# A change to a kernel

A Trainium2 kernel in raw Bass. Each change is traced through the code before it is run; then its result is given, and at the end why.

## The inputs

The reference program's inputs, by name, type and shape:

~~~text
x: float32 [6250, 256]
src: int32 [200000]
dst: int32 [200000]
L0_gnn_W_P_w: float32 [256, 128]
L0_gnn_W_P_b: float32 [128]
L0_gnn_W_pos: float32 [1, 128]
L0_gnn_q1: float32 [128, 128]
L0_gnn_k1: float32 [128, 128]
L0_gnn_v1: float32 [128, 128]
L0_gnn_ln1_s: float32 [128]
L0_gnn_ln1_b: float32 [128]
L0_gnn_q2: float32 [128, 128]
L0_gnn_k2: float32 [128, 128]
L0_gnn_v2: float32 [128, 128]
L0_gnn_ln2_s: float32 [128]
L0_gnn_ln2_b: float32 [128]
L0_gnn_inv_w: float32 [128, 256]
L0_gnn_inv_b: float32 [256]
L0_mix_w_norm1: float32 [256]
L0_mix_w_qkv: float32 [256, 768]
L0_mix_w_out: float32 [256, 256]
L0_mix_b_out: float32 [256]
L0_mix_w_norm2: float32 [256]
L0_ffn_W_gat: float32 [256, 16]
L0_ffn_att_src: float32 [4, 4]
L0_ffn_att_dst: float32 [4, 4]
L0_ffn_b_gat: float32 [16]
L0_ffn_ln_gamma: float32 [16]
L0_ffn_ln_beta: float32 [16]
L0_ffn_W1: float32 [4, 256, 512]
L0_ffn_b1: float32 [4, 512]
L0_ffn_W2: float32 [4, 512, 256]
L0_ffn_b2: float32 [4, 256]
L0_ffn_edge_index: int32 [2, 131072]
~~~

## The kernel

This version passes the check below. Parts that the changes do not touch are left out, as marked.

~~~python
import math
from contextlib import ExitStack, contextmanager
import numpy as np
import concourse.bass as bass
from concourse import mybir
ALU = mybir.AluOpType
ACT = mybir.ActivationFunctionType
AX = mybir.AxisListType.X
AXY = mybir.AxisListType.XY
F32 = mybir.dt.float32
BF16 = mybir.dt.bfloat16
F16 = mybir.dt.float16
I32 = mybir.dt.int32
LANES = 128
PAIR = 2
NODE_TILE = 125
WIDTH = 20
BLOCK = 2 * WIDTH
BUCKETS = 50
RUN = 16
SPANS = 3
SLOTS_F = SPANS * RUN
OWN = 8192
# ... lines 24 to 27 left out
class Chain:
    def __init__(self, eng, sem):
        self.eng, self.sem, self.n = eng, sem, 0
# ... lines 31 to 41 left out
class Graph:
    def __init__(self, nc, name, key, other, edges, parts, nodes):
        self.name, self.key, self.other = name, key, other
        self.parts, self.full = parts, edges // parts
        self.rest = edges - parts * self.full
        self.cols = self.full + (self.rest > 0)
        self.tiles, self.nodes = nodes // NODE_TILE, nodes
        assert self.tiles == BUCKETS
        self.blocks = -(-self.cols // BLOCK)
        self.groups = 2 * self.blocks
        self.width = self.blocks * BLOCK
        self.room = RUN - 1 + PAIR * LANES - 1
        bound = (edges + self.tiles * self.room) // (PAIR * LANES)
        self.pairs = bound + bound % 2
        self.edge_tiles = PAIR * self.pairs
        self.chunks = -(-(self.edge_tiles + SLOTS_F) // LANES)
        self.table = nc.dram_tensor(f"{name}_table", [LANES * LANES * self.chunks], F32, kind="Internal").ap()
        self.loc_rows = nc.dram_tensor(f"{name}_loc_rows", [LANES * LANES * self.chunks], BF16, kind="Internal").ap()
        self.pair_tile = nc.dram_tensor(f"{name}_pair_tile", [self.pairs], I32, kind="Internal").ap()
        self.bases = nc.dram_tensor(f"{name}_bases", [self.groups, 2, BUCKETS * WIDTH], F16, kind="Internal").ap()
# ... lines 62 to 70 left out
NODES = 6250
BLANK_STEP = 15
def constants(nc, ctx):
    def sb(name, shape, dt=F32):
        return ctx.enter_context(nc.sbuf_tensor(name, shape, dt))
# ... lines 76 to 116 left out
def sort_constants(nc, st, kept, pairs, graphs):
    def sb(name, shape, dt=F32):
        return kept.enter_context(nc.sbuf_tensor(f"sort_{name}", shape, dt, side="right"))
# ... lines 120 to 122 left out
    s.low_no = sb("low_no", [LANES, LANES, BLOCK], F16)
# ... lines 124 to 130 left out
    s.prev, s.same, s.before = (sb(n, [LANES, GROUPS]) for n in ("prev", "same", "before"))
# ... lines 132 to 173 left out
def sort_edges(nc, c, s, g):
    p, n, blocks = g.parts, g.groups, g.blocks
    rows = SPANS * LANES
    with ExitStack() as st:
        def sb(name, shape, dt=F32):
            return st.enter_context(nc.sbuf_tensor(f"{g.name}_{name}", shape, dt))
# ... lines 180 to 204 left out
        place_i, low_i, span_i, slot_i = (sb(x, [p, 2, BLOCK], I32) for x in ("place_i", "low_i", "span_i", "slot_i"))
        low, slot = sb("low", [p, 2, BLOCK], F16), sb("slot", [p, 2, BLOCK], F16)
        hot_low = sb("hot_low", [p, 2, LANES, BLOCK], F16)
        hot_slot = sb("hot_slot", [p, SLOTS_F, BLOCK], F16)
        moves = sb("moves", [p, 2, 2, SLOTS_F, BLOCK], F16)
        records = sb("records", [LANES, 2, SLOTS_F])
# ... lines 211 to 213 left out
        base_in = st.enter_context(semaphores(nc, [f"{g.name}_base_in{h}" for h in range(2)]))
# ... lines 215 to 218 left out
        def _(sp):
# ... lines 220 to 225 left out
            sp.dma_start(g.table.rearrange("(p q l) -> p q l", p=LANES, l=LANES),
                         s.zeros[:].unsqueeze(1).broadcast_to([LANES, g.chunks, LANES])).then_inc(m["cleared"], 16)
# ... lines 228 to 237 left out
            for k in range(blocks):
                wait(sp, m["ranked"], 2 * (k - 1))
                sp.dma_start(hot[p:p + 2, k % 2].rearrange("d g b w -> d g (b w)"),
                             g.bases[2 * k:2 * k + 2].rearrange("g d n -> d g n"))\
                    .then_inc(base_in[k % 2], 16)
# ... lines 243 to 245 left out
        def one_hot(dve, k, done):
            wait(dve, m["counted"] if done == k else m["ranked"], k - 1 if done == k else 2 * (k - 1))
            dve.tensor_tensor(hot[0:p, k % 2], s.bucket_no[0:p].unsqueeze(1).broadcast_to([p, 2, BUCKETS, WIDTH]),
                              bucket[:, 2 * k:2 * k + 2].unsqueeze(2).broadcast_to([p, 2, BUCKETS, WIDTH]),
                              ALU.is_equal).then_inc(m["one_hots"], 1)
        @block.vector
        def _(dve):
# ... lines 253 to 344 left out
            for i in range(blocks + 3):
                j, q = i % 2, (i - 1) % 2
                if i < blocks:
                    for h in range(2):
                        dve.wait_ge(m["ranked"], 2 * i + h + 1)
                        ranks = ps_rank[h][0:p].rearrange("p (a x) -> p a x", a=2)[:, :, 0:HALF * WIDTH]
                        dve.tensor_reduce(place_i[:, j, h * WIDTH:(h + 1) * WIDTH],
                                          ranks.rearrange("p a (b w) -> p w a b", w=WIDTH), AXY, ALU.max)\
                            .then_inc(m["reduced"], 1)
                    dve.wait_ge(m["reduced"], 2 * i + 2)
                    wait(dve, m["low16"], i - 1)
                    dve.tensor_scalar(low_i[:, j], place_i[:, j], 4, LANES - 1, ALU.arith_shift_right, ALU.bitwise_and)\
                        .then_inc(m["low"], 1)
# ... lines 358 to 360 left out
                    dve.scalar_tensor_tensor(out=slot_i[:, j], in0=place_i[:, j], scalar=RUN - 1, in1=span_i[:, j],
                                             op0=ALU.bitwise_and, op1=ALU.bitwise_or).then_inc(m["slot"], 1)
                if 0 <= i - 1 < blocks:
                    wait(dve, m["permuted"], i - 2)
# ... lines 365 to 371 left out
                if 0 <= i - 3 < blocks:
                    k = i - 3
                    dve.wait_ge(m["permuted"], k + 1)
                    wait(dve, moved, 16 * SPANS * (k - 1))
                    dve.tensor_reduce(records[:, k % 2], ps_perm[k % 2][:, 0:2 * SLOTS_F]
                                      .rearrange("r (d f) -> r f d", d=2), AX, ALU.add).then_inc(m["records"], 1)
# ... lines 378 to 384 left out
        def _(act):
            for k in range(blocks):
                act.wait_ge(m["low"], k + 1)
                wait(act, m["hot"], k - 1)
                act.copy(low[:, k % 2], low_i[:, k % 2]).then_inc(m["low16"], 1)
                act.wait_ge(m["slot"], k + 1)
                act.copy(slot[:, k % 2], slot_i[:, k % 2]).then_inc(m["slot16"], 1)
        @block.tensor
        def _(pe):
# ... lines 394 to 423 left out
            def permute(k):
                pe.wait_ge(m["hot"], k + 1)
                wait(pe, m["records"], k - 1)
# ... lines 427 to 429 left out
                ins.then_inc(m["permuted"], 1)
            for k in range(blocks):
                pe.wait_ge(m["one_hots"], blocks + k + 1)
                pe.wait_ge(base_in[k % 2], 16 * (k // 2 + 1))
                for h in range(2):
                    wait(pe, m["reduced"], 2 * (k - 1) + h + 1)
# ... lines 436 to 439 left out
                    ins.then_inc(m["ranked"], 1)
# ... lines 441 to 445 left out
        def _(pool):
# ... lines 447 to 449 left out
            for k in range(blocks):
                pool.wait_ge(m["records"], k + 1)
                wait(pool, moved, 16 * SPANS * k)
                for a in range(SPANS):
                    at_row = k * SPANS + a
                    pool.indirect_dma_start(flat, bass.IndirectOffsetOnAxis(ap=dest_sb[:, at_row:at_row + 1], axis=0),
                                            records[:, k % 2, a * RUN:(a + 1) * RUN], None).then_inc(moved, 16)
# ... lines 457 to 465 left out
def unpack(nc, st, c, g, also=None, loc_type=BF16, sign=1.0):
# ... lines 467 to 522 left out
def wait(eng, sem, value):
    if not isinstance(value, int) or value > 0:
        eng.wait_ge(sem, value)
def pipeline(eng, total, slots, parts):
    lags = [lag for lag, _ in parts]
    def step(round_, offset):
        for lag, part in parts:
            n = offset + lag
            if isinstance(round_, int) and not 0 <= round_ * slots + n < total:
                continue
            part(round_ * slots + n, round_ + n // slots, n % slots)
# ... lines 534 to 542 left out
def edge_steps(eng, total, parts, beside=None, last=0):
    lags = [lag for lag, _ in parts]
    for n in range(-max(lags), max(total - min(lags), last)):
# ... lines 546 to 549 left out
        if beside is not None:
            beside(n)
# ... lines 552 to 558 left out
class TileNumbers:
    def __init__(self, nc, eng, tile_of, g):
        self.nc, self.eng, self.tile_of, self.g = nc, eng, tile_of, g
        self.held = {}
        self.load(0)
    def load(self, first):
# ... lines 565 to 567 left out
        _, values = self.nc.values_load_multi_w_load_instructions(
            self.tile_of[0:1, first:first + count], engines=[self.eng.engine], min_val=0, max_val=self.g.tiles - 1,
            skip_runtime_bounds_check_because="the sort writes numbers of node tiles")
# ... lines 571 to 574 left out
def load_local(sp, g, local, sems, used, beside=None, last=0):
# ... lines 576 to 580 left out
    edge_steps(sp, g.edge_tiles // GROUP, [(0, part)], beside, last)
# ... lines 582 to 593 left out
D = HEADS * HEAD
SUMS = D + HEADS
def attend(nc, c, name, g, qs, kv, acc, beside):
    with ExitStack() as st:
        def sb(n, shape, dt=F32):
            return st.enter_context(nc.sbuf_tensor(f"{name}_{n}", shape, dt))
# ... lines 600 to 609 left out
        tile_of = sb("tile_of", [1, g.pairs], I32)
        ps_q, ps_sum = psum("ps_q"), psum("ps_sum")
        ps_dve = st.enter_context(nc.psum_tensor(f"{name}_ps_dve", [LANES, 512], F32))
        weights = ps_dve[:, LANES:LANES + GROUP * HEADS].rearrange("p (e h) -> p e h", e=GROUP)
        m = sem_set(nc, st, name, ["tiles_in", "gaps", "one_hots", "near_hots", "q_ready", "prods",
                                   "dots", "clips", "exps", "exps_out", "weighted", "summed", "added"])
# ... lines 616 to 622 stand in the diff
        def _(sp):
            sp.dma_start(tile_of[:], g.pair_tile.rearrange("(a n) -> a n", a=1)).then_inc(m["tiles_in"], 16)
            side.sync(sp)
            load_local(sp, g, local, m, m["near_hots"], lambda n: side.load(sp, n), side.last)
            side.finish(sp)
        @block.gpsimd
        def _(pool):
            gather_rows(pool, g, lambda j, e: kv_e[:, j, e, :], kv, m["gathered"], used=m["weighted"])
        @block.tensor
        def _(pe):
            pe.wait_ge(m["tiles_in"], 16)
            numbers = TileNumbers(nc, pe, tile_of, g)
            def fetch_q(k, r, j):
                pe.wait_ge(m["near_hots"], k + 1)
                wait(pe, m["prods"], k - 1)
                for p in range(per):
                    t = numbers.of(k * per + p)
                    for e in range(PAIR * p, PAIR * (p + 1)):
                        ins = pe.matmul(ps_q[j % 2][:, e * D:(e + 1) * D], hot_t[:, j % 2, e * LANES:(e + 1) * LANES],
                                        at(qs, t), start=True, stop=True)
# ... lines 643 to 655 left out
            edge_steps(pe, total, [(-2, add_up), (1, fetch_q)], lambda n: side.tensor(pe, n), side.last)
        @block.scalar
        def _(act):
# ... lines 659 to 673 left out
            edge_steps(act, total, [(1, one_hot), (0, exps), (2, gaps)], lambda n: side.scalar(act, n), side.last)
        @block.vector
        def _(dve):
# ... lines 677 to 685 left out
            def near_hot(k, r, j):
                dve.wait_ge(m["local_in"][j], (r + 1) * 16)
                wait(dve, m["q_ready"], k - 1)
                dve.tensor_scalar(hot_t[:, j % 2, :], local[0:NODE_TILE, j], c.lane_no[0:NODE_TILE, :], None, ALU.is_equal)\
# ... lines 690 to 717 left out
GIN = 256
KC = GIN // LANES
# ... lines 720 to 729 left out
class Keys:
    def __init__(self, nc, c, ins, st, tiles, x_turned, ratio, key_values, key_sums, wkv, zeros, ps_kv, ps_sum):
        def sb(n, shape):
            return st.enter_context(nc.sbuf_tensor(f"keys_{n}", shape, F32))
        self.c, self.ins, self.tiles, self.x_turned, self.ratio = c, ins, tiles, x_turned, ratio
        self.key_values, self.key_sums = key_values, key_sums
        self.wkv, self.w1 = wkv.rearrange("p (c n) -> p c n", c=KC), sb("w1", [LANES, KC])
        self.xT = sb("xT", [LANES, 2, KC, NODE_TILE])
        self.k_raw, self.k_exp, self.k = (sb(n, [NODE_TILE, GIN]) for n in ("k_raw", "k_exp", "k"))
        self.v = sb("v", [NODE_TILE, 2, KC, LANES + 1])
        self.ps_kv, self.zeros, self.ps_sums = ps_kv, zeros, ps_sum[:, 0:KC * (LANES + 1)]
        self.ps_sum = [ps_sum[:, ch * (LANES + 1):(ch + 1) * (LANES + 1)] for ch in range(KC)]
        self.m = sem_set(nc, st, "keys", ["w_in", "w_ready", "kv_ps", "k_copied", "v_copied", "k_min", "k_exped",
                                          "k_ready", "summed", "values"])
        self.x_in = st.enter_context(semaphores(nc, [f"keys_x_in{h}" for h in range(2)]))
        self.last = KEYS_PACE * (tiles - 1) + 11
# ... lines 746 to 749 left out
        m, ins = self.m, self.ins
# ... lines 751 to 809 left out
    def scalar(self, act, n):
        m = self.m
        t = self.tile_at(n, 4)
        if t is not None:
            act.wait_ge(m["kv_ps"], t + 1)
            wait(act, m["k_ready"], t)
            act.activation(self.k_raw[:], self.ps_kv[0:NODE_TILE, 0:GIN], ACT.Identity, scale=at2(self.ratio, t))\
                .then_inc(m["k_copied"], 1)
            wait(act, m["summed"], t - 1)
            act.activation(self.v[:, t % 2, :, 0:LANES],
                           self.ps_kv[0:NODE_TILE, GIN:2 * GIN].rearrange("p (c n) -> p c n", c=KC), ACT.Identity,
                           scale=at2(self.ratio, t)).then_inc(m["v_copied"], 1)
# ... lines 822 to 826 left out
class Placed:
    def __init__(self, nc, c, st, g):
        self.g, self.blocks, self.first, self.moved = g, g.blocks, SCATTER_FIRST, c.moved[g.name]
        self.dest = st.enter_context(nc.sbuf_tensor("placed_dest", [LANES, g.blocks * SPANS], I32))
        self.late = st.enter_context(nc.sbuf_tensor("placed_late", [LANES, g.blocks - SCATTER_FIRST, SLOTS_F], F32))
        self.early = None
    def records(self, k):
        return self.early[:, k] if k < self.first else self.late[:, k - self.first]
    def scatter(self, pool, begin, end):
        flat = self.g.table.rearrange("(n e) -> n e", e=1)
        for k in range(begin, end):
            wait(pool, self.moved, 16 * SPANS * k)
            for a in range(SPANS):
                at_row = k * SPANS + a
                pool.indirect_dma_start(flat, bass.IndirectOffsetOnAxis(ap=self.dest[:, at_row:at_row + 1], axis=0),
                                        self.records(k)[:, a * RUN:(a + 1) * RUN], None).then_inc(self.moved, 16)
    def scattered(self, pool, end):
        pool.wait_ge(self.moved, 16 * SPANS * end)
class Steps:
    def __init__(self, eng, sem):
        self.eng, self.sem, self.n = eng, sem, 0
    def __call__(self, ins):
        ins.then_inc(self.sem, 1)
        self.n = self.n + 1
    def wait(self):
        wait(self.eng, self.sem, self.n)
PREP, COUNT, COUNT_GAP, MID, LOOP, LOOP_PACE, ROUNDS = 6, 15, 30, 75, 158, 9, 4
# ... lines 854 to 860 stand in the diff
        here = 0
        def sb(lanes, shape, dt, at=None):
            nonlocal here
            size = 2 if dt == F16 else 4
            count = math.prod(shape)
            begin = here if at is None else at
            words = -(-count * size // 4)
            if at is None:
                here = here + words
            assert begin + words <= arena.shape[1]
            flat = arena[0:lanes, begin:begin + words]
            flat = (flat if dt == F32 else flat.bitcast(dt))[:, 0:count]
            if len(shape) == 2:
                return flat.rearrange("p (a b) -> p a b", b=shape[1])
            if len(shape) == 3:
                return flat.rearrange("p (a b c) -> p a b c", b=shape[1], c=shape[2])
            return flat
        self.bucket = sb(p, [2 * blocks, WIDTH], F16)
        self.digits = sb(p, [2, blocks, BLOCK], F16)
        self.hot = sb(LANES, [2, BUCKETS, WIDTH], F16)
        self.base16 = sb(n, [2, BUCKETS * WIDTH], F16)
# ... lines 882 to 888 stand in the diff
        shared = here
        placed.early = sb(LANES, [placed.first, SLOTS_F], F32)
        self.hot_low = sb(p, [LANES, BLOCK], F16)
        self.hot_slot = sb(p, [SLOTS_F, BLOCK], F16)
        self.moves = sb(p, [2, SLOTS_F * BLOCK], F16).rearrange("p d (f w) -> p d f w", w=BLOCK)
        here = shared
        self.key, self.other, self.bucket_i, self.record, self.part_i = (sb(p, [g.cols], I32) for _ in range(5))
# ... lines 896 to 898 left out
        self.base_i, self.base_d = (sb(n, [BUCKETS, WIDTH], I32) for _ in range(2))
        self.group_sum, self.shift, self.rows_f, self.tiles_f = (sb(n, [BUCKETS], F32) for _ in range(4))
        self.rows_i, self.tiles_i = (sb(n, [BUCKETS], I32) for _ in range(2))
        self.row0, self.tile0, self.dest = (sb(n, [small], F32) for _ in range(3))
        self.dest_i, self.dest_d = (sb(n, [small], I32) for _ in range(2))
        self.dest_f, self.dest_step = (sb(n, [2, small], F32) for _ in range(2))
        self.past = sb(small, [blocks, SPANS * LANES], F16, at=shared)
        self.m = sem_set(nc, st, "late", ["lists_in", "edges_in", "rest_clear", "steps", "half_hots", "counted", "copied",
                                          "sums_in", "sums", "digits_out", "bases_out", "turn_in", "turned", "dests_in",
                                          "dests", "dest_ready", "owners", "tile_ready", "tiles_out", "cleared",
                                          "base_in", "hots", "ranked", "reduced", "low", "slot", "spread", "permuted", "records"])
        self.last = LOOP + LOOP_PACE * (blocks - 1) + 20
    def block_at(self, n, offset):
        k, late = divmod(n - LOOP - offset, LOOP_PACE)
        return k if late == 0 and 0 <= k < self.g.blocks else None
    def count_at(self, n, offset):
        h, i = divmod(n - COUNT - offset, COUNT_GAP)
        return (h, i) if 0 <= h < 2 and i < self.g.blocks else None
    def sync(self, sp):
        m, g = self.m, self.g
        for to, edges in ((self.key, g.key), (self.other, g.other)):
            deal(sp, to[:, 0:g.full], edges[0:g.parts * g.full].rearrange("(p n) -> p n", p=g.parts), m["lists_in"])
        sp.dma_start(g.table.rearrange("(p q l) -> p q l", p=LANES, l=LANES),
                     self.s.zeros[:].unsqueeze(1).broadcast_to([LANES, g.chunks, LANES])).then_inc(m["cleared"], 16)
        words = BLANK_STEP * g.source.shape[1]
        pieces = 2 * BLANK_STEP
        sp.dma_start(g.source[NODES:NODES + BLANK_STEP * LANES].rearrange("(p k) d -> p (k d)", p=LANES)
                     .rearrange("p (q l) -> p q l", q=pieces),
                     self.s.zeros[:, 0:words // pieces].unsqueeze(1).broadcast_to([LANES, pieces, words // pieces]))\
            .then_inc(m["cleared"], 16)
    def load(self, sp, n):
# ... lines 930 to 943 left out
        if k is not None:
            if k == 0:
                sp.wait_ge(m["bases_out"], 16)
            wait(sp, m["ranked"], ROUNDS * k)
            sp.dma_start(self.hot[g.parts:g.parts + 2].rearrange("d g b w -> d g (b w)"),
                         g.bases[2 * k:2 * k + 2].rearrange("g d n -> d g n")).then_inc(m["base_in"], 16)
# ... lines 950 to 952 left out
    def prepare(self, dve, n):
        m, g, step = self.m, self.g, self.steps
# ... lines 955 to 973 left out
        if n == PREP + 3:
            step.wait()
            step(dve.tensor_scalar(self.part_i, self.other, float(g.nodes - 1), float(OWN), ALU.min, ALU.add))
# ... lines 977 to 995 left out
        m, p, step = self.m, self.g.parts, self.steps
# ... lines 997 to 1013 left out
    def middle(self, dve, n):
        m, g, step = self.m, self.g, self.steps
# ... lines 1016 to 1113 left out
        if n == MID + 41:
            dve.wait_ge(m["dests"], 1)
            dests = self.ps[:, 0:at_half].rearrange("r (k a d) -> r d k a", a=SPANS, d=2)
            step(dve.tensor_tensor(self.low_dest, dests[:, 1],
                                   self.s.row_start[:].unsqueeze(1).broadcast_to([LANES, g.blocks, SPANS]), ALU.add))
            step.wait()
            dve.scalar_tensor_tensor(out=self.placed.dest[:].rearrange("r (k a) -> r k a", a=SPANS), in0=dests[:, 0],
# ... lines 1121 to 1128 left out
    def one_hot(self, dve, k, h):
        p = self.g.parts
        dve.tensor_tensor(self.hot[0:p, h], self.s.low_no[0:p, 0:BUCKETS, 0:WIDTH],
                          self.bucket[:, 2 * k + h].unsqueeze(1).broadcast_to([p, BUCKETS, WIDTH]), ALU.is_equal)\
            .then_inc(self.m["hots"], 1)
    def loop(self, dve, n):
        m, g, step = self.m, self.g, self.steps
        p = g.parts
        k = self.block_at(n, -1)
        if k is not None:
            if k == 0:
                dve.wait_ge(m["counted"], 2 * g.blocks)
            wait(dve, m["ranked"], ROUNDS * k - 2)
            self.one_hot(dve, k, 0)
        k = self.block_at(n, 2)
        if k is not None:
            wait(dve, m["ranked"], ROUNDS * k)
            self.one_hot(dve, k, 1)
        for r in range(ROUNDS):
            k = self.block_at(n, 3 + r)
            if k is not None:
                dve.wait_ge(m["ranked"], ROUNDS * k + r + 1)
                wait(dve, m["slot"], k)
                dve.tensor_reduce(self.place_i[:, r * PART:(r + 1) * PART],
                                  self.ps_rank[r % 2][0:p, 0:BUCKETS * PART].rearrange("p (b w) -> p w b", w=PART),
                                  AX, ALU.max).then_inc(m["reduced"], 1)
        k = self.block_at(n, 7)
        if k is not None:
            dve.wait_ge(m["reduced"], ROUNDS * (k + 1))
            wait(dve, m["spread"], 4 * k)
            dve.tensor_scalar(self.low_i, self.place_i, 4, LANES - 1, ALU.arith_shift_right, ALU.bitwise_and)\
                .then_inc(m["low"], 1)
            step(dve.tensor_scalar(self.span_i, self.place_i, 11, 4, ALU.arith_shift_right, ALU.logical_shift_left))
            step.wait()
            dve.scalar_tensor_tensor(out=self.slot_i, in0=self.place_i, scalar=RUN - 1, in1=self.span_i,
                                     op0=ALU.bitwise_and, op1=ALU.bitwise_or).then_inc(m["slot"], 1)
        for half in range(2):
            k = self.block_at(n, 9 + half)
            if k is not None:
                dve.wait_ge(m["low"], k + 1)
                wait(dve, m["permuted"], k)
                rows = slice(half * LANES // 2, (half + 1) * LANES // 2)
                dve.tensor_tensor(self.hot_low[:, rows], self.s.low_no[0:p, rows],
                                  self.low_i.unsqueeze(1).broadcast_to([p, LANES // 2, BLOCK]), ALU.is_equal)\
                    .then_inc(m["spread"], 1)
        k = self.block_at(n, 11)
        if k is not None:
            dve.wait_ge(m["slot"], k + 1)
            step(dve.tensor_tensor(self.hot_slot, self.s.low_no[0:p, OWN // LANES:OWN // LANES + SLOTS_F],
                                   self.slot_i.unsqueeze(1).broadcast_to([p, SLOTS_F, BLOCK]), ALU.is_equal))
        for d in range(2):
            k = self.block_at(n, 12 + d)
            if k is not None:
                step.wait()
                dve.tensor_tensor(self.moves[:, d], self.hot_slot,
                                  self.digits[:, d, k].unsqueeze(1).broadcast_to([p, SLOTS_F, BLOCK]), ALU.mult)\
                    .then_inc(m["spread"], 1)
        k = self.block_at(n, 18)
        if k is not None:
            dve.wait_ge(m["permuted"], k + 1)
            dve.tensor_reduce(self.placed.records(k), self.ps[:, 0:2 * SLOTS_F].rearrange("r (d f) -> r f d", d=2), AX,
                              ALU.add).then_inc(m["records"], 1)
    def vector(self, dve, n):
# ... lines 1192 to 1198 left out
        if n == self.last - 1:
            dve.wait_ge(self.m["records"], self.g.blocks)
            dve.wait_ge(self.m["dest_ready"], 1)
    def tensor(self, pe, n):
# ... lines 1203 to 1240 left out
            pe.matmul(self.ps[0:1, 0:half], s.ones16[0:BUCKETS, :], self.past_tile[:, half:], start=True, stop=True)\
                .then_inc(m["owners"], 1)
        for r in range(ROUNDS):
            k = self.block_at(n, 2 + r)
            if k is not None:
                h, w = divmod(r * PART, WIDTH)
                if k + r == 0:
                    pe.wait_ge(self.banks_free, KC)
                pe.wait_ge(m["hots"], 2 * k + h + 1)
                pe.wait_ge(m["base_in"], 16 * (k + 1))
                wait(pe, m["reduced"], ROUNDS * k + r - 1)
                pe.matmul(self.ps_rank[r % 2][0:p, 0:BUCKETS * PART].rearrange("p (b w) -> p b w", w=PART),
                          s.rank[0:p + 2, 0:p], self.hot[0:p + 2, h, :, w:w + PART], start=True, stop=True)\
                    .then_inc(m["ranked"], 1)
        for q in range(4):
            k = self.block_at(n, 14 + q)
            if k is not None:
                if q == 0:
                    pe.wait_ge(m["spread"], 4 * (k + 1))
                    wait(pe, m["records"], k)
                    if k == 0:
                        pe.wait_ge(m["tile_ready"], 2)
                for w in range(q * BLOCK // 4, (q + 1) * BLOCK // 4):
                    ins = pe.matmul(self.ps[:, 0:2 * SLOTS_F], self.hot_low[:, :, w], self.moves[:, :, :, w],
                                    start=w == 0, stop=w == BLOCK - 1)
# ... lines 1266 to 1277 stand in the diff
        self.sort.sync(sp)
        self.keys.sync(sp)
    def load(self, sp, n):
        self.keys.load(sp, n)
        self.sort.load(sp, n)
    def finish(self, sp):
        self.sort.finish(sp)
    def vector(self, dve, n):
        self.keys.vector(dve, n)
        self.sort.vector(dve, n)
    def tensor(self, pe, n):
        self.keys.tensor(pe, n)
        self.sort.tensor(pe, n)
    def scalar(self, act, n):
        self.keys.scalar(act, n)
class Mix:
    def __init__(self, nc, c, ins, st, X, x_in, mean, rstd, mean_rstd, mix_rstd, key_values, key_sums):
        def sb(n, shape, dt=F32):
            return st.enter_context(nc.sbuf_tensor(f"mix_{n}", shape, dt))
        def psum(n):
            return st.enter_context(nc.psum_tensor(f"mix_{n}", [LANES, 512], F32))
        self.c, self.ins, self.X, self.tiles, self.two = c, ins, X, X.shape[1], KC * NODE_TILE
        self.mean, self.rstd, self.mean_rstd, self.mix_rstd = mean, rstd, mean_rstd, mix_rstd
        self.key_values, self.key_sums, self.x_in = key_values, key_sums, x_in
        self.wq, self.wo = sb("wq", [LANES, KC, GIN]), sb("wo", [LANES, KC, GIN])
        self.w1 = sb("w1", [LANES, KC])
        self.b, self.w2 = sb("b", [1, GIN]), sb("w2", [NODE_TILE, GIN])
        self.xr = sb("xr", [NODE_TILE, GIN])
        self.xT = sb("xT", [LANES, KC, NODE_TILE])
        self.q_raw, self.q, self.den, self.o = (sb(n, [LANES, self.two]) for n in ("q_raw", "q", "den", "o"))
        self.H = sb("H", [NODE_TILE, MIX_RING, GIN])
        self.square, self.scaled = self.xr, sb("scaled", [NODE_TILE, GIN])
        self.shift = sb("shift", [NODE_TILE, GIN])
        self.ms = sb("ms", [NODE_TILE, self.tiles])
        turned_q, self.ps_o, self.ps_h = (psum(n) for n in ("ps_t_q", "ps_o", "ps_h"))
        self.ps_t, self.ps_q = turned_q[:, 0:self.two], turned_q[:, self.two:2 * self.two]
        self.m = sem_set(nc, st, "mix", ["w_in", "w_ready", "normed", "turned", "turned_sb", "q_ps", "q_copied",
                                         "q_min", "q_exped", "q_ready", "o_ps", "den", "inverse", "o_ready", "h_ps",
                                         "h_base", "h_out", "squared", "stepped", "shifted", "ms", "root", "roots", "scaled",
                                         "finished"])
        self.last = MIX_PACE * (self.tiles - 1) + 21 + MIX_BATCH
# ... lines 1319 to 1325 left out
        m, ins = self.m, self.ins
# ... lines 1327 to 1505 left out
def enter(nc, c, ins, x_in, X, E, qs, kv, acc, mean, rstd, mean_rstd, mix_rstd, ratio, x_turned):
    tiles = X.shape[1]
    chunks = tiles // CHUNK
    early = CHUNK + 4
    with ExitStack() as st:
        def sb(n, shape, dt=F32):
            return st.enter_context(nc.sbuf_tensor(f"enter_{n}", shape, dt))
# ... lines 1513 to 1558 left out
        def _(pool):
            pool.memset(acc[:], 0.0).then_inc(m["cleared"], 1)
            pool.wait_ge(m["cleared"], 1)
        @block.vector
        def _(dve):
# ... lines 1564 to 1580 left out
            def deviation(t):
# ... lines 1582 to 1585 left out
                dve.tensor_tensor(ratio[:, a], ratio[:, a], var[:, a], ALU.mult).then_inc(m["ms_ready"], 1)
            def scales(t):
# ... lines 1588 to 1592 left out
                dve.tensor_tensor(mix_rstd[:, a], ratio[:, a], rstd[:, a], ALU.mult).then_inc(m["scales"], 1)
# ... lines 1594 to 1653 left out
        def _(act):
# ... lines 1655 to 1669 left out
            def copy_kv(t, h):
                act.wait_ge(m["qkv"], t + 1)
                act.copy(qs[:, t], ps_p[0:NODE_TILE, 0:D]).then_inc(m["q_copied"], 1)
# ... lines 1673 to 1691 left out
class Norm:
    def __init__(self, nc, c, name, st, acc, E, scale, shift):
        def sb(n, shape):
            return st.enter_context(nc.sbuf_tensor(f"{name}_{n}", shape, F32))
        self.c, self.acc, self.E, self.scale, self.shift = c, acc, E, scale, shift
        self.s, self.b = sb("s", [NODE_TILE, D]), sb("b", [NODE_TILE, D])
        self.mean, self.var = sb("mean", [NODE_TILE, E.shape[1]]), sb("var", [NODE_TILE, E.shape[1]])
        self.tmp = sb("tmp", [NODE_TILE, CHUNK, D])
        self.m = sem_set(nc, st, name, ["w_in", "var_ready", "root_ready", "normed"])
# ... lines 1701 to 1730 left out
def between(nc, c, ins, acc, E, qs, kv, placed):
    tiles = E.shape[1]
    chunks = tiles // CHUNK
    with ExitStack() as st:
        def sb(n, shape, dt=F32):
            return st.enter_context(nc.sbuf_tensor(f"between_{n}", shape, dt))
# ... lines 1737 to 1760 left out
        def _(pool):
            for i in range(chunks):
                pool.wait_ge(normal.m["normed"], i + 1)
                pool.memset(acc[:, i * CHUNK:(i + 1) * CHUNK], 0.0).then_inc(m["cleared"], 1)
# ... lines 1765 to 1791 left out
        def _(act):
# ... lines 1793 to 1796 left out
            def copy_qkv(t, h):
                act.wait_ge(m["qkv"], t + 1)
                act.copy(qs[:, t], ps_p[h][0:NODE_TILE, 0:D]).then_inc(m["q_copied"], 1)
# ... lines 1800 to 1811 left out
def leave(nc, c, ins, acc, E, X, mean, rstd, row, a_dst, best, table, x_rows, x_turned, layer, rows_stored, placed):
    tiles = E.shape[1]
    chunks = tiles // CHUNK
    with ExitStack() as st:
        def sb(n, shape, dt=F32):
            return st.enter_context(nc.sbuf_tensor(f"leave_{n}", shape, dt))
# ... lines 1818 to 1862 left out
        def _(pe):
# ... lines 1864 to 1874 left out
            def turn_x(t, h):
# ... lines 1876 to 1880 left out
                ins.then_inc(m["x_turned"], 1)
# ... lines 1882 to 1900 left out
        def _(act):
# ... lines 1902 to 1905 left out
            def norm(t, h):
                act.wait_ge(m["stats"], t // CHUNK + 1)
                wait(act, m["x_turned"], t - 1)
                act.activation(xn[:, h, :], X[:, t], ACT.Identity, scale=at2(rstd, t), bias=at2(mean_rstd, t))\
                    .then_inc(m["normed"], 1)
            def copy_x_turned(t, h):
                act.wait_ge(m["x_turned"], t + 1)
# ... lines 1913 to 1973 left out
def neighbour_max(nc, c, g, table, best, src_sb, layer, rows_stored):
    with ExitStack() as st:
        def sb(n, shape, dt=F32):
            return st.enter_context(nc.sbuf_tensor(f"max_{n}", shape, dt))
# ... lines 1978 to 1992 left out
        spread = [m["spread0"], m["spread1"], m["spread2"], m["spread3"]]
# ... lines 1994 to 2011 left out
        def _(pe):
# ... lines 2013 to 2019 left out
            def spread_a(k, r, j):
                pe.wait_ge(m["a_sb"], k + 1)
                for n in range(4):
                    wait(pe, topped[n], k)
                    pe.matmul(ps_b[n][0:NODE_TILE, :], c.pick_head[:, n, :], a_t[:, j % 2, :], start=True, stop=True)\
                        .then_inc(spread[n], 1)
# ... lines 2026 to 2038 left out
        def _(dve):
# ... lines 2040 to 2047 left out
            def tops(k, r, j):
                dve.wait_ge(m["far_ready"], k + 1)
                wait(dve, m["maxed"], 2 * (k - 2) + 2)
                for n in range(4):
                    dve.wait_ge(spread[n], k + 1)
# ... lines 2053 to 2068 left out
    tiles = row.shape[1]
    with ExitStack() as st:
        def sb(n, shape):
            return st.enter_context(nc.sbuf_tensor(f"self_{n}", shape, F32))
# ... lines 2073 to 2100 left out
def neighbour_sum(nc, c, g, src_sb, node_info, gacc, ans):
    pairs = WIDE // PAIR
    with ExitStack() as st:
        def sb(n, shape, dt=F32):
            return st.enter_context(nc.sbuf_tensor(f"gs_{n}", shape, dt))
# ... lines 2106 to 2141 left out
        def _(pool):
            def weigh(k, r, j):
                pool.wait_ge(m["exps"], k + 1)
                pool.tensor_tensor(vals[:, k % 4, :, 0:FE].rearrange("p e (h x) -> p e h x", h=FH),
                                  src_of(k)[:, :, 0:FE].rearrange("p e (h x) -> p e h x", h=FH),
                                  vals[:, k % 4, :, FE:FE + FH].unsqueeze(3)
                                  .broadcast_to([LANES, WIDE, FH, EXPERTS]), ALU.mult).then_inc(m["weighted"], 1)
# ... lines 2149 to 2152 left out
            def low(k, r, j):
# ... lines 2154 to 2209 left out
        def _(dve):
# ... lines 2211 to 2219 left out
            def one_hot(k, r, j):
                wait(dve, m["summed"], (k - 4) + 1)
                dve.tensor_tensor(hot[:, k % 4], node_no[:], g.loc[:, bass.ds(k * WIDE, WIDE)].unsqueeze(2)
                                  .broadcast_to([LANES, WIDE, NODE_TILE]), ALU.is_equal).then_inc(m["one_hots"], 1)
# ... lines 2224 to 2250 left out
    tiles = gacc.shape[1]
    with ExitStack() as st:
        def sb(n, shape):
            return st.enter_context(nc.sbuf_tensor(f"gate_{n}", shape, F32))
# ... lines 2255 to 2325 left out
class Experts:
    def __init__(self, nc, c, ins, tiles, x_turned, outs, st):
        def sb(n, shape):
            return st.enter_context(nc.sbuf_tensor(f"ex_{n}", shape, F32, side="right"))
        self.nc, self.c, self.ins, self.x_turned, self.outs = nc, c, ins, x_turned, outs
        self.steps = tiles // 2
        self.units = self.steps * PARTS
        self.w1 = sb("w1", [LANES, EXPERTS, KC, HIDDEN])
        self.w2 = sb("w2", [LANES, EXPERTS, HC, GIN])
        self.b1 = sb("b1", [LANES, EXPERTS, HC])
        self.b2 = sb("b2", [NODE_TILE, EXPERTS, GIN])
        self.m = sem_set(nc, st, "ex", ["w_in", "hidden", "gelus", "summed", "added"])
        self.loads = 16 * (2 + 2 * EXPERTS)
        self.last = FIRST + (self.units + 16) * 4 // 3 + 2
    def load_weights(self, sp):
        m, ins = self.m, self.ins
# ... lines 2342 to 2348 left out
        def sb(n, shape):
            return st.enter_context(self.nc.sbuf_tensor(f"ex_{n}", shape, F32))
# ... lines 2351 to 2360 left out
    def load_x(self, sp, s):
        wait(sp, self.m["hidden"], PARTS * (s - 1))
        sp.dma_start(self.xT[:, s % 2].rearrange("p t c n -> p t (c n)"),
                     self.x_turned[2 * s:2 * s + 2].rearrange("t p f -> p t f")).then_inc(self.x_in[s % 2], 16)
# ... lines 2365 to 2434 left out
class Answer:
    def __init__(self, nc, st, x_rows, outs, tiles):
        self.nc, self.x_rows, self.outs, self.pairs = nc, x_rows, outs, tiles // 2
        self.early = st.enter_context(nc.sbuf_tensor("ans_early", [NODE_TILE, EARLY, 2, ALL], F32, side="right"))
        self.loaded = st.enter_context(semaphores(nc, [f"ans_loaded{j}" for j in range(HELD)]))
    def more(self, st):
        self.late = st.enter_context(self.nc.sbuf_tensor("ans_late", [NODE_TILE, HELD - EARLY, 2, ALL], F32))
    def slot(self, p):
# ... lines 2443 to 2448 left out
def answer(nc, ans, gate, out):
    with ExitStack() as st:
# ... lines 2451 to 2473 left out
        def _(dve):
            for p in range(pairs):
                dve.wait_ge(ans.loaded[p % HELD], 64 * (p // HELD + 1))
                for e in range(EXPERTS):
                    for n in range(2):
                        x = ans.slot(p)[:, n, EXPERTS * GIN:ALL]
                        if e:
                            dve.wait_ge(m["added"], PARTS * p + 2 * e + n - 1)
                        dve.scalar_tensor_tensor(out=x, in0=ans.slot(p)[:, n, e * GIN:(e + 1) * GIN],
                                                 scalar=at(gate, 2 * p + n)[:, e:e + 1], in1=x, op0=ALU.mult,
                                                 op1=ALU.add).then_inc(m["added"], 1)
def program(nc, ins, out):
    with ExitStack() as ctx:
        moved = {n: ctx.enter_context(nc.semaphore(f"{n}_moved")) for n in ("gnn", "gat")}
        gathered = {n: [ctx.enter_context(nc.semaphore(f"{n}_gathered{j}")) for j in range(SLOTS)]
                    for n in ("att1", "att2", "max")}
        c = constants(nc, ctx)
        c.moved, c.gathered = moved, gathered
        gnn = Graph(nc, "gnn", ins["src"], ins["dst"], 200000, NODE_TILE, 6250)
        ei = ins["L0_ffn_edge_index"]
        gat = Graph(nc, "gat", ei[1], ei[0], 131072, NODE_TILE, 6250)
        tiles = gnn.tiles
        kv = nc.dram_tensor("kv", [NODES + BLANK_STEP * LANES, 2 * D], F32, kind="Internal").ap()
        x_rows = nc.dram_tensor("x_rows", [gnn.nodes, GIN], F32, kind="Internal").ap()
        x_turned = nc.dram_tensor("x_turned", [tiles, LANES, KC * NODE_TILE], F32, kind="Internal").ap()
        outs = nc.dram_tensor("outs", [tiles, NODE_TILE, EXPERTS * GIN], F32, kind="Internal").ap()
        rows = nc.dram_tensor("rows", [NODES + BLANK_STEP * LANES, ROW], F32, kind="Internal").ap()
        gnn.source, gat.source = kv, rows
        rows_stored, = ctx.enter_context(semaphores(nc, ["rows_stored"]))
        kept = ExitStack()
        marks = place(nc, c, gnn, kept, max(gnn.pairs, gat.pairs))
        def sb(stack, name, shape, dt=F32):
            return stack.enter_context(nc.sbuf_tensor(name, shape, dt))
# ... lines 2507 to 2509 left out
        arena = sb(x_stack, "X", [LANES, tiles * GIN])
        X = arena[0:NODE_TILE, :].rearrange("p (t d) -> p t d", d=GIN)
        with ExitStack() as gs:
            placed = Placed(nc, c, gs, gat)
            E = sb(gs, "E", [NODE_TILE, tiles, D])
            x_in = gs.enter_context(semaphores(nc, [f"x_in{i}" for i in range(tiles // CHUNK)]))
            x_again = gs.enter_context(semaphores(nc, [f"x_again{i}" for i in range(tiles // CHUNK)]))
            unpack(nc, gs, c, gnn, lambda sp: load_x(sp, ins, X, x_in), F32, -1.0)
            acc = sb(gs, "acc", [NODE_TILE, tiles, SUMS])
            mean_rstd, mix_rstd, ratio = (sb(gs, n, [NODE_TILE, tiles]) for n in ("mean_rstd", "mix_rstd", "ratio"))
            key_values = sb(gs, "key_values", [LANES, KC, LANES])
            key_sums = sb(gs, "key_sums", [LANES, KC, LANES])
            mix = dict(ins=ins, X=X, x_in=x_again, mean=mean, rstd=rstd, mean_rstd=mean_rstd, mix_rstd=mix_rstd,
                       key_values=key_values, key_sums=key_sums)
            with ExitStack() as qs_stack:
# ... lines 2525 to 2535 stand in the diff
            leave(nc, c, ins, acc, E, X, mean, rstd, row, a_dst, best, rows, x_rows, x_turned, layer, rows_stored,
                  placed)
        x_stack.close()
        gate = sb(ctx, "gate", [NODE_TILE, tiles, EXPERTS])
        with ExitStack() as gs:
            gacc = sb(gs, "gacc", [NODE_TILE, tiles, FE + FH])
            node_info = sb(gs, "node_info", [NODE_TILE, tiles, SPLIT, 2 * FH], BF16)
            with ExitStack() as edges:
                src_sb = sb(edges, "src_sb", [LANES, gat.edge_tiles, FE + FH])
                unpack(nc, edges, c, gat)
                neighbour_max(nc, c, gat, rows, best, src_sb, layer, rows_stored)
# ... lines 2547 to 2549 left out
                neighbour_sum(nc, c, gat, src_sb, node_info, gacc, ans)
# ... lines 2551 to 2558 left out
    arrays, ins = {}, {}
# ... lines 2560 to 2562 left out
        ins[name] = nc.dram_tensor(f"in_{name}", a.shape, mybir.dt.from_np(a.dtype), kind="ExternalInput").ap()
# ... lines 2564 to 2567 left out
~~~

## The check

Each version is built for the chip and then run in the instruction-level simulator with its race detector on. The run must end, and the outputs must be finite and agree with the reference within bounds. A version can fail by a data race, a semaphore race, a deadlock, NaN or inf, wrong values, a read of memory that it has not written, or a refusal by the build. The simulator fills memory that was never written with NaN and refuses most reads of bytes that still belong to an earlier tile.

## Change 1, to the kernel above

~~~diff
--- before.py
+++ after.py
@@ -616,7 +616,7 @@
         m["gathered"] = c.gathered[name]
         m["local_in"] = st.enter_context(semaphores(nc, [f"{name}_local_in{j}" for j in range(SLOTS)]))
         total = g.edge_tiles // GROUP
-        side = beside(st)
+        side = beside(st, ps_dve)
         block = st.enter_context(nc.Block())
         per = GROUP // PAIR
         @block.sync
@@ -854,7 +854,7 @@
 PART = BLOCK // ROUNDS
 PASTS, DESTS = 5, 14
 class LateSort:
-    def __init__(self, nc, c, st, s, g, arena, placed, banks):
+    def __init__(self, nc, c, st, s, g, arena, placed, banks, ps_dve):
         self.nc, self.c, self.s, self.g, self.placed = nc, c, s, g, placed
         self.ps_rank, self.ps = banks[0:2], banks[2]
         p, n, blocks = g.parts, g.groups, g.blocks
@@ -882,7 +882,8 @@
         self.past_tile = sb(BUCKETS, [g.pairs], F16)
         self.tiles_sb = sb(1, [g.pairs], I32)
         self.low_dest = sb(LANES, [blocks, SPANS], F32)
-        self.place_i, self.low_i, self.span_i, self.slot_i = (sb(p, [BLOCK], I32) for _ in range(4))
+        self.place_i, self.span_i = (sb(p, [BLOCK], I32) for _ in range(2))
+        self.low_i, self.slot_i = (ps_dve[0:p, i * BLOCK:(i + 1) * BLOCK].bitcast(I32) for i in range(2))
         small = BUCKETS + 1
         self.row0_t, self.tile0_t = sb(small, [n], F32), sb(BUCKETS, [1], F32)
         self.step_t = sb(small, [2, blocks], F16)
@@ -1266,12 +1267,12 @@
                 if q == 3:
                     ins.then_inc(m["permuted"], 1)
 class KeysAndSort:
-    def __init__(self, nc, c, ins, st, tiles, x_turned, ratio, key_values, key_sums, marks, g, arena, placed):
+    def __init__(self, nc, c, ins, st, tiles, x_turned, ratio, key_values, key_sums, marks, g, arena, placed, ps_dve):
         banks = [st.enter_context(nc.psum_tensor(f"late_ps{i}", [LANES, 512], F32)) for i in range(3)]
         free = arena.shape[1] - 2 * KC * GIN
         self.keys = Keys(nc, c, ins, st, tiles, x_turned, ratio, key_values, key_sums, arena[:, free:], marks.zeros,
                          banks[0], banks[1])
-        self.sort = LateSort(nc, c, st, marks, g, arena[:, 0:free], placed, banks)
+        self.sort = LateSort(nc, c, st, marks, g, arena[:, 0:free], placed, banks, ps_dve)
         self.sort.banks_free = self.keys.m["values"]
         self.last = self.sort.last
     def sync(self, sp):
@@ -2525,11 +2526,11 @@
                 qs = sb(qs_stack, "qs", [NODE_TILE, tiles, D])
                 enter(nc, c, ins, x_in, X, E, qs, kv, acc, mean, rstd, mean_rstd, mix_rstd, ratio, x_turned)
                 attend(nc, c, "att1", gnn, qs, kv, acc,
-                       lambda st: KeysAndSort(nc, c, ins, st, tiles, x_turned, ratio, key_values, key_sums, marks, gat,
-                                              arena, placed))
+                       lambda st, ps_dve: KeysAndSort(nc, c, ins, st, tiles, x_turned, ratio, key_values, key_sums, marks,
+                                                      gat, arena, placed, ps_dve))
                 kept.close()
                 between(nc, c, ins, acc, E, qs, kv, placed)
-                attend(nc, c, "att2", gnn, qs, kv, acc, lambda st: Mix(nc, c, st=st, **mix))
+                attend(nc, c, "att2", gnn, qs, kv, acc, lambda st, ps_dve: Mix(nc, c, st=st, **mix))
             row, a_dst, best = (routed.enter_context(nc.sbuf_tensor(n, [NODE_TILE, tiles, width], F32, side="right"))
                                 for n, width in (("row", ROW), ("a_dst", FH), ("best", FH)))
             layer = Experts(nc, c, ins, tiles, x_turned, outs, weights)
~~~

### Trace

1. Hunks in order.
- `attend`: `beside(st)` becomes `beside(st, ps_dve)`, handing over one PSUM bank, [128, 512] fp32.
- `LateSort.__init__`: gains `ps_dve`.
- Allocation: `place_i` and `span_i` stay in the arena. `low_i` becomes `ps_dve[0:p, 0:40]` and `slot_i` becomes `ps_dve[0:p, 40:80]`, both bitcast to int32. Every later arena offset drops by 80 words.
- `KeysAndSort`: takes `ps_dve` and forwards it.
- `program`: both lambdas take two arguments. The att2 lambda ignores the second.

2. Names and lifetime. `ps_dve` is created in `attend` before `side = beside(st, ps_dve)`, on the same stack `st`. The sort's instructions run inside that attend's block, so the bank outlives them. Both printed calls of `attend` pass a two-parameter lambda, and `Mix(nc, c, st=st, **mix)` is built as before. `LateSort(...)` receives nine values for `nc, c, st, s, g, arena, placed, banks, ps_dve`, in matching order. No argument mismatch.

3. Shapes. `BLOCK` is 40, so the views are [p, 40] with p = 125 for gat. `self.low_i.unsqueeze(1).broadcast_to([p, 64, 40])` works on a 2-D view, the rank the arena helper returned before. Byte offsets are 0 and 160, ending at 320 of 2048: element-aligned and inside one bank.

4. Overlap with `weights`. `weights` starts at column `LANES` = 128, and the new bytes end at column 79, leaving 48 columns between them. Could something else occupy columns 0 to 127? The printed lines name only `weights` in this tensor. Lines 643 to 655, 659 to 673, 677 to 685 and 690 to 717 are left out, so other uses are not visible. No printed line contradicts the placement.

5. Writes into PSUM. `dve.tensor_scalar(self.low_i, self.place_i, 4, LANES - 1, ...)` has an int32 output. The Trainium skill's page on PSUM requires a 4-byte dtype for VectorE writes, so this is legal. `scalar_tensor_tensor(out=self.slot_i, in0=self.place_i, ..., in1=self.span_i, ...)` also writes int32, and both of its inputs remain in SBUF. The bitwise stages therefore still see int32 in and int32 out.

6. Reads. Could any instruction now have two PSUM tensor inputs? The same PSUM page says the second one would read as zeros.
- `hot_low`: in0 is `s.low_no` in SBUF, in1 is `low_i` in PSUM. One.
- `hot_slot`: in0 is `s.low_no`, in1 is `slot_i`. One.
- `moves`: `hot_slot` and `digits`, both SBUF. None.
- The reduce into `place_i` reads `ps_rank` and writes SBUF. One.
- The `span_i` shift uses `place_i` and `span_i`, both SBUF.

The rule holds everywhere printed. A broadcast read with step 0 stays in the row and takes its partitions from dim 0.

7. Which engines touch the two views? The old sort's `act.copy(low..., low_i...)` uses its own `low_i` tensor inside `sort_edges`, not these. In `LateSort`, writers and readers are all in `loop(self, dve, n)`. TensorE reads `hot_low` and `moves`, which stay in the arena, so there is no illegal TensorE read of PSUM. `KeysAndSort.scalar` calls only the keys part. No GpSimd or DMA operand becomes PSUM; `digits_out`, `turn_in` and the others concern other tensors.

8. Ordering for block 0 (n = LOOP + 7). The wait is `reduced >= 4`, then `low_i` is written and `low` = 1. `span_i` is stepped and waited, `slot_i` is written and `slot` = 1. At offsets 9 and 10, `dve.wait_ge(m["low"], 1)` precedes the two reads, giving `spread` 1 and 2. At offset 11 `slot >= 1` precedes `hot_slot`. At offsets 12 and 13 `step.wait()` precedes the `moves`, giving `spread` 3 and 4. Read-after-write is covered by completion increments.

9. Reuse at block 1 (pace 9, n = LOOP + 16). `wait(dve, m["spread"], 4)` precedes the new `low_i`. Both hot_low halves have been counted, and the `hot_slot` read finished under the step wait before `moves`. A middle block k = 10 waits for 40, and the last block waits 4 * (blocks - 1). The bank has a single buffer per view, as before.

10. Bank collisions. `ps_dve` is a separate bank from `late_ps0..2`, `ps_q` and `ps_sum`. VectorE against itself is a strict FIFO and no collision pair. The question is whether another engine reaches `weights`. ScalarE's `exps` part is left out, and if it wrote there, `loop` on VectorE would share the bank with nothing between them. The printed allocation does not show it. The tensor is named for the vector engine and separated from `psum(...)`, which points to VectorE alone. This remains the one open exposure.

11. Arena move. 80 words fewer before `shared` moves `early`, `hot_low`, `key`, `past` and their neighbours together. Overlays measured from `shared` keep the same relative overlap, and the assert against `arena.shape[1]` only loosens. All offsets stay whole 4-byte words. The keys region starts at `free`, computed independently.

12. Start quadrants. All operands start at partition 0, so the two-input hang condition does not arise.

13. Weighing. Dtype, one-PSUM-input, ordering and lifetime all close on printed lines. The riskiest new access is the `low_i` write in the bank that also holds `weights`. Column disjointness (0 to 79 against 128 up) closes the byte overlap, while freedom from a ScalarE access rests on unprinted lines. The forecast is a pass; if it fails, a bank conflict between VectorE and ScalarE is the likeliest cause.

Verdict before the run: it passes the check (chance of passing: 73 in 100).

### Result

The version failed with a data race.

~~~text
PsumBankConflict: PSUM bank conflict (core 0): DVE WRITE(att1_ps_dve) and the earlier Activation WRITE(att1_ps_dve) both use PSUM bank 4, partitions 0-31, and nothing orders them: the earlier instruction is Activation instruction #1564 and engine DVE is only synchronized with Activation instructions through #1557.
Prior Instruction I-30580 : ACT Activation wait:S[att1_clips]>=166 out=[dt.float32@att1_ps_dve_set+128:[[512, 128], [1, 32]]] in=[dt.float32@att1_clipped_set+32:[[64, 128], [1, 32]], 0, 1, 0] func=ActivationFunctionType.Exp  update:S[att1_exps]++1
Current Instruction I-40047 : DVE TensorScalarPtr wait:S[late_reduced]>=4 out=[dt.int32@att1_ps_dve_set:[[512, 125], [1, 40]]] in=[dt.int32@X_set+4547:[[12800, 125], [1, 40]], 4, 127] op0=AluOpType.arith_shift_right reverse0=False op1=AluOpType.bitwise_and reverse1=False apply_transpose=False is_tensor_scalar_addr=False is_scalar_tensor_tensor=False is_tensor_tensor_scan=False negate_second_output=False  update:S[late_low]++1
~~~

## Trying a fix

Step 10 found it: Activation #1564 writes `att1_ps_dve` from column 128 (`Exp`), while DVE's `low_i` write waits only for `late_reduced>=4`, and DVE is only synchronized with Activation through #1557. The `ps_dve` view line sets it off. The views need banks that ScalarE leaves alone and TensorE can respect: `ps_rank`.

~~~diff
--- before.py
+++ after.py
@@ -884,5 +884,5 @@
         self.low_dest = sb(LANES, [blocks, SPANS], F32)
         self.place_i, self.span_i = (sb(p, [BLOCK], I32) for _ in range(2))
-        self.low_i, self.slot_i = (ps_dve[0:p, i * BLOCK:(i + 1) * BLOCK].bitcast(I32) for i in range(2))
+        self.low_i, self.slot_i = (self.ps_rank[i][0:p, 0:BLOCK].bitcast(I32) for i in range(2))
         small = BUCKETS + 1
         self.row0_t, self.tile0_t = sb(small, [n], F32), sb(BUCKETS, [1], F32)
@@ -1251,4 +1251,6 @@
                 pe.wait_ge(m["base_in"], 16 * (k + 1))
                 wait(pe, m["reduced"], ROUNDS * k + r - 1)
+                if r < 2:
+                    wait(pe, m["spread"], 4 * k - 2 + r)
                 pe.matmul(self.ps_rank[r % 2][0:p, 0:BUCKETS * PART].rearrange("p (b w) -> p b w", w=PART),
                           s.rank[0:p + 2, 0:p], self.hot[0:p + 2, h, :, w:w + PART], start=True, stop=True)\
~~~

Both views stay in PSUM, written after all four ranks are reduced. Before reusing bank 0, TensorE waits for both `hot_low` halves; before bank 1, for the first `moves`, which follows the `hot_slot` read. The new risk is a deadlock: the bank 1 wait meets its DVE increment in the same step, 9k + 3, but that increment needs only rank round 0, from the step before. Left-out users of these banks or crossed waits are less likely, so a pass is favoured. Chance of passing: 86 in 100.

The patched version passed the check.

The run confirms the new banks and two waits together, not on a chip; neither wait was tested alone. The patch cures the fault, giving up the spare columns, some freedom to rank ahead and any use of the `ps_dve` argument. "banks that ScalarE leaves alone" holds only after `banks_free`: `Keys.scalar` reads `self.ps_kv`, `banks[0]`. "needs only rank round 0" omits the earlier `permuted` waits; the left-out waits of `attend` were guessed harmless.

## Why change 1 failed

Rule (the Trainium skill's page on PSUM, and the message): two engines whose accesses nothing orders conflict by bank and 32-partition quadrant, whatever the columns. Before the change the scratch lay in SBUF, so the sort never touched this bank.

A chip could go wrong too, if the two accesses overlap in time: that page measures `PSUM_COLLISION` for a ScalarE write against a VectorE write at disjoint columns, with colliding writes mostly dropped.

The trace in hindsight. Step 10 met the right question and left it open: the name "points to VectorE alone". A tensor's name is no evidence of who writes it. Printed code pointed the other way: `edge_steps(act, total, [(1, one_hot), (0, exps), (2, gaps)], ...)` runs `exps` on ScalarE, the semaphores include `exps` and `exps_out`, and `weights` lies in this bank. That made a ScalarE access likely, though not certain. `loop` has no wait on `exps`, and its waits are all on the sort's own counts.

Step 7 checked only the sort and `KeysAndSort.scalar`, although `attend` has its own ScalarE stream running beside them. Step 4 compared columns, which cannot separate engines within a bank. Step 13 kept the bank question as a residue, yet forecast a pass. It also listed ordering among the points that "all close on printed lines", though no printed line orders this bank's accesses across engines. The orderings in steps 8 and 9 hold, but they order VectorE against itself only. The patched version needed an order against TensorE as well, because its banks are shared with the rank matmuls.

To carry over. When scratch moves into spare columns of an existing PSUM bank, list every engine stream that uses that bank, including the host function's own. For each one on another engine that touches the same 32-partition quadrants, find the wait or chain of waits that orders it against the new accesses; disjoint columns are no protection.
